# A change to a kernel

A Trainium2 kernel in raw Bass. Each change is traced through the code before it is run; then its result is given, and at the end why.

## The inputs

The reference program's inputs, by name, type and shape:

~~~text
dense_ctx: float32 [2048, 16]
ids: int32 [2048, 40]
tbl_0: float32 [125000, 64]
tbl_1: float32 [125000, 64]
tbl_2: float32 [125000, 64]
tbl_3: float32 [1000, 64]
tbl_4: float32 [1000, 64]
tbl_5: float32 [1250, 64]
tbl_6: float32 [1250, 64]
tbl_7: float32 [12500, 64]
tbl_8: float32 [1250, 64]
tbl_9: float32 [12500, 64]
tbl_10: float32 [1250, 64]
tbl_11: float32 [1250, 64]
tbl_12: float32 [1250, 64]
tbl_13: float32 [1250, 64]
tbl_14: float32 [1000, 64]
tbl_15: float32 [1000, 64]
tbl_16: float32 [12500, 64]
tbl_17: float32 [12500, 64]
tbl_18: float32 [12500, 64]
tbl_19: float32 [1000, 64]
tbl_20: float32 [1250, 64]
tbl_21: float32 [1250, 64]
tbl_22: float32 [12500, 64]
tbl_23: float32 [1250, 64]
tbl_24: float32 [1250, 64]
tbl_25: float32 [1000, 64]
tbl_26: float32 [12500, 64]
tbl_27: float32 [1250, 64]
tbl_28: float32 [1250, 64]
tbl_29: float32 [1000, 64]
tbl_30: float32 [1000, 64]
tbl_31: float32 [1000, 64]
tbl_32: float32 [1000, 64]
tbl_33: float32 [1000, 64]
tbl_34: float32 [1250, 64]
tbl_35: float32 [1250, 64]
tbl_36: float32 [1000, 64]
tbl_37: float32 [1000, 64]
tbl_38: float32 [1250, 64]
tbl_39: float32 [1000, 64]
W_top1: float32 [796, 512]
b_top1: float32 [512]
W_top2: float32 [512, 256]
b_top2: float32 [256]
W_top3: float32 [256, 1]
L0_rec_param: float32 [64, 780, 64]
~~~

## The kernel

This version passes the check below.

~~~python
from contextlib import ExitStack
import concourse.bass as bass
from concourse import mybir
F32 = mybir.dt.float32
F32R = mybir.dt.float32r
I32 = mybir.dt.int32
ALU = mybir.AluOpType
ACT = mybir.ActivationFunctionType
P = 128
E = 64
FIELDS = 40
BATCH = 2048
DENSE = 16
H1, H2 = 512, 256
TILES = FIELDS // 2
NB = 512
CHUNKS = BATCH // NB
BT = NB // P
UNITS = [(m, k) for m in range(TILES) for k in range(m + 1)]
NU = len(UNITS)
BLOCKS = [(u, jj, k == m) for u, (m, k) in enumerate(UNITS) for jj in ((0, 1) if k < m else (1,))]
NBLK = len(BLOCKS)
BLOCKS_OF = [[b for b, (v, _, _) in enumerate(BLOCKS) if v == u] for u in range(NU)]
IDX = FIELDS * BT
PIECE = 10
NPIECE = NBLK // PIECE
PW = PIECE * P
RAW_SLOTS, W_SLOTS = 2, 4
G_SLOTS = 10
Q_SLOTS = 5
T_SLOTS = 3
PROD_SLOTS = 10
LAG = 3
ZB = 64
ZT = -(-NBLK // ZB)
DENSE_ROW = 16
GROUPS = 4
SUMS = 2 * GROUPS
START = 1
HEAD_TILES = 4
HEAD_PIECES = 3
TOWER_AT = 15
HEAD_GATHERS = 10
POOL_FROM = 9
LAST = NU - TILES
LAST_BLOCK = BLOCKS_OF[LAST][0]
HEAD_AT = [LAST + 6 + 3 * t for t in range(HEAD_TILES)]
PREP_LEAD = 7
SUB_DELAY = 2
def pair(i, j):
    return i * FIELDS - i * (i + 1) // 2 + j - i - 1
def z_row(b):
    t, v = divmod(b, ZB)
    return t, 32 * (v % GROUPS) + 2 * (v // GROUPS)
def first_unit(m):
    return m * (m + 1) // 2
def units_through_piece(n):
    return BLOCKS[PIECE * (n + 1) - 1][0] + 1 if n >= 0 else 0
def sums_before(u):
    return -(-(BLOCKS_OF[u][-1] + 1) // SUMS) * SUMS if u >= 0 else 0
def prep_unit(m):
    return max(first_unit(s) for s in range(m) if m * m - s * s >= PREP_LEAD)
def prep_plan():
    transposes, splits = {}, {}
    for m in range(HEAD_TILES, TILES):
        transposes.setdefault(prep_unit(m), []).append(m)
        splits.setdefault(min(prep_unit(m) + SUB_DELAY, first_unit(m)), []).append(m)
    return transposes, splits
def pool_plan():
    gather_time, lead, tower_time = 20, 10, 48
    needed = {m: BLOCKS_OF[prep_unit(m)][0] for m in range(HEAD_TILES, TILES)}
    needed.update({TILES + t: LAST_BLOCK + 2 * (u - LAST) for t, u in enumerate(HEAD_AT)})
    needed.update({TILES + m: NBLK + tower_time + needed[m] for m in range(HEAD_TILES, HEAD_GATHERS)})
    tasks, start = [], float("inf")
    for m in reversed(range(HEAD_GATHERS, TILES + HEAD_GATHERS)):
        start = min(needed[m], start) - gather_time
        tasks.append((start - lead, "gather", m))
    for n in range(HEAD_PIECES, NPIECE):
        tasks.append((PIECE * (n - HEAD_PIECES) + 3, "split", n))
    return [(kind, n) for _, kind, n in sorted(tasks)]
def bilinear_tower(nc, tables, idx, dense_t, weights, w1z, b1c, w2p, b2c, w3c, out):
    prep_before, split_before = prep_plan()
    with ExitStack() as ctx:
        def sb(name, shape, dt=F32):
            return ctx.enter_context(nc.sbuf_tensor(name, shape, dt))
        def ps(name, shape):
            return ctx.enter_context(nc.psum_tensor(name, shape, F32))
        def sem(name):
            return ctx.enter_context(nc.semaphore(name))
        idx_now = sb("idx_now", [P, IDX], I32)
        rows = sb("rows", [P, G_SLOTS, BT, 2 * E])
        e_t = sb("e_t", [P, TILES, NB])
        q_even = sb("q_even", [P, Q_SLOTS, NB], F32R)
        q_odd = sb("q_odd", [P, Q_SLOTS, NB], F32R)
        w_raw = sb("w_raw", [P, RAW_SLOTS, PW])
        w_hi = sb("w_hi", [P, W_SLOTS, PW], F32R)
        w_lo = sb("w_lo", [P, W_SLOTS, PW], F32R)
        prod = sb("prod", [P, PROD_SLOTS, 2, NB])
        z_t = sb("z_t", [P, ZT, NB])
        w1 = sb("w1", [P, ZT, H1])
        w2 = sb("w2", [P, H1 // P, H2])
        w3 = sb("w3", [P, H2 // P])
        b1 = sb("b1", [P, H1 // P])
        b2 = sb("b2", [P, H2 // P])
        h1 = prod[:, 0:2, :, :].rearrange("p s a n -> p (s a) n")
        h2 = prod[:, 2, :, :]
        y = z_t[0:1, 0, :]
        dense = sb("dense", [DENSE, NB])
        ident = sb("ident", [P, P])
        strip = sb("strip", [P, 62])
        place = sb("place", [DENSE, 32])
        t_ps = [ps(f"t_ps{i}", [P, 2, NB]) for i in range(T_SLOTS)]
        z_ps = ps("z_ps", [P, NB])
        tr_ps = ps("tr_ps", [P, NB])
        consts = sem("consts")
        strip_written = sem("strip_written")
        idx_taken = sem("idx_taken")
        idx_in = sem("idx_in")
        mlp_in = sem("mlp_in")
        slot_reused = sem("slot_reused")
        gathered = [sem(f"gathered{i}") for i in range(G_SLOTS)]
        raw_in = [sem(f"raw_in{i}") for i in range(RAW_SLOTS)]
        dense_in = sem("dense_in")
        w_hi_ready = sem("w_hi_ready")
        w_lo_ready = sem("w_lo_ready")
        transposed = sem("transposed")
        q_hi_ready = sem("q_hi_ready")
        q_ready = sem("q_ready")
        t_ready = sem("t_ready")
        t_free = sem("t_free")
        summed = sem("summed")
        dense_placed = sem("dense_placed")
        z_copied = sem("z_copied")
        h1_ps = sem("h1_ps")
        h1_ready = sem("h1_ready")
        h2_ps = sem("h2_ps")
        h2_ready = sem("h2_ready")
        y_ps = sem("y_ps")
        y_ready = sem("y_ready")
        y_out = sem("y_out")
        block = ctx.enter_context(nc.Block())
        @block.sync
        def _(sp):
            def load_piece(c, n):
                cols = weights[:, (n % NPIECE) * PW:(n % NPIECE + 1) * PW]
                for half in range(2):
                    sp.dma_start(w_raw[E * half:E * half + E, n % RAW_SLOTS, :], cols).then_inc(
                        raw_in[n % RAW_SLOTS], 16)
            for n in range(RAW_SLOTS):
                load_piece(0, n)
            with sp.Fori(0, CHUNKS) as c:
                for n in range(RAW_SLOTS, NPIECE):
                    sp.wait_ge(w_lo_ready, c * NPIECE + n - RAW_SLOTS + 1)
                    load_piece(c, n)
                    if n == TOWER_AT:
                        with sp.If(c < 1):
                            for dst, src in ((b1[:, :], b1c), (b2[:, :], b2c), (w3[:, :], w3c),
                                             (w2[:, :, :], w2p), (w1[:, :, :], w1z)):
                                sp.dma_start(dst, src).then_inc(mlp_in, 16)
                with sp.If(c < CHUNKS - 1):
                    for n in range(NPIECE, NPIECE + RAW_SLOTS):
                        sp.wait_ge(w_lo_ready, c * NPIECE + n - RAW_SLOTS + 1)
                        load_piece(c, n)
        @block.gpsimd
        def _(pool):
            pool.dma_start(idx_now[:, :], idx[:, 0:IDX]).then_inc(idx_in, 16)
            nc.gpsimd.memset(ident[:, :], 0.0).then_inc(consts, 1)
            nc.gpsimd.memset(place[:, :], 0.0).then_inc(consts, 1)
            pool.wait_ge(consts, 2)
            nc.gpsimd.affine_select(out=ident[:, :], in_=ident[:, :], compare_op=ALU.not_equal, fill=1.0,
                                    base=0, pattern=[[-1, P]], channel_multiplier=1).then_inc(consts, 1)
            nc.gpsimd.affine_select(out=place[:, :], in_=place[:, :], compare_op=ALU.not_equal, fill=1.0,
                                    base=DENSE_ROW, pattern=[[-1, 32]], channel_multiplier=1).then_inc(consts, 1)
            def gather(c, m, slot_taken):
                slot = m % G_SLOTS
                if slot_taken:
                    pool.wait_ge(transposed, c * TILES + m - G_SLOTS + 1)
                    pool.sem_inc(slot_reused, 1)
                for f in range(2):
                    for t in range(BT):
                        col = ((m % TILES) * 2 + f) * BT + t
                        nc.gpsimd.indirect_dma_start(
                            out=rows[:, slot, t, E * f:E * f + E], out_offset=None, in_=tables[(m % TILES) * 2 + f],
                            in_offset=bass.IndirectOffsetOnAxis(ap=idx_now[:, col:col + 1], axis=0),
                        ).then_inc(gathered[slot], 16)
            def split(c, n):
                if n in (HEAD_PIECES, POOL_FROM):
                    pool.wait_ge(w_lo_ready, c * NPIECE + n)
                pool.wait_ge(w_hi_ready, c * NPIECE + n + 1)
                nc.gpsimd.tensor_tensor(w_lo[:, n % W_SLOTS, :], w_raw[:, n % RAW_SLOTS, :],
                                        w_hi[:, n % W_SLOTS, :].bitcast(F32), ALU.subtract).then_inc(w_lo_ready, 1)
            plan = pool_plan()
            turn = plan.index(("gather", TILES))
            pool.wait_ge(idx_in, 16)
            for m in range(HEAD_GATHERS):
                gather(0, m, False)
            with pool.Fori(0, CHUNKS) as c:
                for at, (kind, n) in enumerate(plan):
                    if at == turn:
                        with pool.If(c < CHUNKS - 1):
                            for slot in range(G_SLOTS):
                                pool.wait_ge(gathered[slot], (c + 1) * (TILES // G_SLOTS) * 2 * BT * 16)
                            pool.dma_start(idx_now[:, :], idx[:, bass.ds(nc.s_assert_within(c + 1, 1, CHUNKS - 1) * IDX, IDX)]).then_inc(idx_in, 16)
                            pool.wait_ge(idx_in, (c + 2) * 16)
                            pool.sem_inc(idx_taken, 1)
                    if kind == "split" and n < POOL_FROM:
                        with pool.If(c > 0):
                            split(c, n)
                    elif kind == "split":
                        split(c, n)
                    elif n < TILES:
                        gather(c, n, n >= G_SLOTS)
                    else:
                        with pool.If(c < CHUNKS - 1):
                            gather(c, n, True)
        @block.scalar
        def _(act):
            def round_weights(c, n, slot_taken):
                act.wait_ge(raw_in[n % RAW_SLOTS], (c * (NPIECE // RAW_SLOTS) + n // RAW_SLOTS + 1) * 32)
                if slot_taken:
                    act.wait_ge(t_ready, START + c * NU + units_through_piece(n - W_SLOTS))
                nc.scalar.activation(w_hi[:, n % W_SLOTS, :], w_raw[:, n % RAW_SLOTS, :],
                                     ACT.Copy).then_inc(w_hi_ready, 1)
            def prepare(c, m, slot_taken):
                act.wait_ge(transposed, c * TILES + m + 1)
                if m >= TILES:
                    act.wait_ge(t_free, c * NU + (LAST + m - TILES) + 1 + T_SLOTS)
                tile, slot = m % TILES, m % Q_SLOTS
                nc.scalar.activation(e_t[:, tile, :], tr_ps[:, :], ACT.Copy)
                if slot_taken:
                    act.wait_ge(t_ready, START + c * NU + first_unit(m - Q_SLOTS + 1))
                nc.scalar.activation(q_even[0:E, slot, :], tr_ps[0:E, :], ACT.Copy)
                nc.scalar.activation(q_odd[E:P, slot, :], tr_ps[E:P, :], ACT.Copy).then_inc(q_hi_ready, 1)
            def copy_z(c, t):
                if t < ZT - 1:
                    act.wait_ge(summed, START + c * NBLK + (t + 1) * ZB)
                else:
                    act.wait_ge(dense_placed, START + c + 1)
                nc.scalar.activation(z_t[:, t, :], z_ps[:, :], ACT.Copy).then_inc(z_copied, 1)
            def tower(c):
                act.wait_ge(mlp_in, 5 * 16)
                for h in range(H1 // P):
                    act.wait_ge(h1_ps, c * (H1 // P) + h + 1)
                    nc.scalar.activation(h1[:, h, :], t_ps[h // 2][:, h % 2, :], ACT.Relu,
                                         bias=b1[:, h:h + 1]).then_inc(h1_ready, 1)
                for h in range(H2 // P):
                    act.wait_ge(h2_ps, c * (H2 // P) + h + 1)
                    nc.scalar.activation(h2[:, h, :], t_ps[2][:, h, :], ACT.Relu,
                                         bias=b2[:, h:h + 1]).then_inc(h2_ready, 1)
                act.wait_ge(y_ps, c + 1)
                nc.scalar.activation(y, t_ps[2][0:1, 0, :], ACT.Copy).then_inc(y_ready, 1)
                act.wait_ge(y_ready, START + c + 1)
                act.dma_start(out[:, bass.ds(c * NB, NB)], y).then_inc(y_out, 16)
                act.wait_ge(y_out, (c + 1) * 16)
            act.sem_inc(z_copied, START)
            act.sem_inc(y_ready, START)
            for n in range(HEAD_PIECES):
                round_weights(0, n, False)
            prepare(0, 0, False)
            with act.Fori(0, CHUNKS) as c:
                act.wait_ge(dense_placed, START + c)
                act.dma_start(dense[:, :], dense_t[:, bass.ds(c * NB, NB)]).then_inc(dense_in, 16)
                for u, (m, k) in enumerate(UNITS):
                    if k == 0 and 0 < m < HEAD_TILES:
                        with act.If(c < 1):
                            prepare(c, m, False)
                    for tile in prep_before.get(u, ()):
                        prepare(c, tile, tile >= Q_SLOTS)
                    if u in HEAD_AT:
                        with act.If(c < CHUNKS - 1):
                            prepare(c, TILES + HEAD_AT.index(u), True)
                    for b in BLOCKS_OF[u]:
                        if b % PIECE == 0:
                            n = b // PIECE + HEAD_PIECES
                            if n < NPIECE:
                                round_weights(c, n, True)
                            elif n < NPIECE + HEAD_PIECES - 1:
                                with act.If(c < CHUNKS - 1):
                                    round_weights(c, n, True)
                    for b in BLOCKS_OF[max(u - LAG - 1, 0)]:
                        if u > LAG and b % ZB == ZB - 1:
                            copy_z(c, b // ZB)
                copy_z(c, ZT - 1)
                with act.If(c < CHUNKS - 1):
                    round_weights(c, NPIECE + HEAD_PIECES - 1, True)
                tower(c)
        @block.vector
        def _(dve):
            dve.sem_inc(t_free, T_SLOTS)
            nc.vector.memset(strip[:, :], 0.0).then_inc(strip_written, 1)
            dve.wait_ge(strip_written, 1)
            nc.vector.memset(strip[0:E, 30:31], 1.0).then_inc(strip_written, 1)
            nc.vector.memset(strip[E:P, 31:32], 1.0).then_inc(strip_written, 1)
            def remainders(c, m):
                tile, slot = m % TILES, m % Q_SLOTS
                dve.wait_ge(q_hi_ready, c * TILES + m + 1)
                nc.vector.tensor_tensor(q_even[E:P, slot, :], e_t[0:E, tile, :],
                                        q_even[0:E, slot, :].bitcast(F32), ALU.subtract)
                nc.vector.tensor_tensor(q_odd[0:E, slot, :], e_t[E:P, tile, :],
                                        q_odd[E:P, slot, :].bitcast(F32), ALU.subtract).then_inc(q_ready, 1)
            def split(c, n):
                dve.wait_ge(w_hi_ready, c * NPIECE + n + 1)
                nc.vector.tensor_tensor(w_lo[:, n % W_SLOTS, :], w_raw[:, n % RAW_SLOTS, :],
                                        w_hi[:, n % W_SLOTS, :].bitcast(F32), ALU.subtract).then_inc(w_lo_ready, 1)
            for n in range(HEAD_PIECES):
                split(0, n)
            remainders(0, 0)
            with dve.Fori(0, CHUNKS) as c:
                for u, (m, k) in enumerate(UNITS):
                    if k == 0 and 0 < m < HEAD_TILES:
                        with dve.If(c < 1):
                            remainders(c, m)
                    for tile in split_before.get(u, ()):
                        remainders(c, tile)
                    for b in BLOCKS_OF[u]:
                        n = b // PIECE + HEAD_PIECES
                        if b % PIECE == PIECE - 2 and n < POOL_FROM:
                            with dve.If(c < 1):
                                split(c, n)
                    dve.wait_ge(t_ready, START + c * NU + u + 1)
                    dve.wait_ge(summed, START + c * NBLK + sums_before(u - PROD_SLOTS))
                    dst, src = prod[:, u % PROD_SLOTS, :, :], t_ps[u % T_SLOTS]
                    if k < m:
                        nc.vector.tensor_tensor(dst, src[:, :, :],
                                                e_t[:, k, :].unsqueeze(1).broadcast_to([P, 2, NB]),
                                                ALU.mult).then_inc(t_free, 1)
                    else:
                        nc.vector.tensor_tensor(dst[0:E, 1, :], src[0:E, 1, :], e_t[0:E, k, :],
                                                ALU.mult).then_inc(t_free, 1)
                with dve.If(c < CHUNKS - 1):
                    dve.wait_ge(w_lo_ready, (c + 1) * NPIECE)
                    for n in range(NPIECE, NPIECE + HEAD_PIECES - 1):
                        split(c, n)
                    for m in range(TILES, TILES + HEAD_TILES):
                        remainders(c, m)
                    split(c, NPIECE + HEAD_PIECES - 1)
        @block.tensor
        def _(pe):
            for s in (t_ready, summed, dense_placed):
                pe.sem_inc(s, START)
            pe.wait_ge(consts, 4)
            pe.wait_ge(strip_written, 3)
            def transpose_tile(c, m, ps_taken):
                slot = m % G_SLOTS
                pe.wait_ge(gathered[slot], (c * (TILES // G_SLOTS) + m // G_SLOTS + 1) * 2 * BT * 16)
                if ps_taken:
                    pe.wait_ge(q_hi_ready, c * TILES + m)
                for t in range(BT):
                    last = nc.tensor.transpose(tr_ps[:, P * t:P * t + P], rows[:, slot, t, :], ident[:, :])
                last.then_inc(transposed, 1)
            def bilinear(c, u):
                m, k = UNITS[u]
                if k == 0:
                    pe.wait_ge(q_ready, c * TILES + m + 1)
                pe.wait_ge(t_free, c * NU + u + 1)
                if u == 2:
                    pe.wait_ge(y_ready, START + c)
                for b in BLOCKS_OF[u]:
                    _, jj, _ = BLOCKS[b]
                    n, o = b // PIECE, b % PIECE * P
                    if b % PIECE == 0:
                        pe.wait_ge(w_lo_ready, c * NPIECE + n + 1)
                    q = (q_even, q_odd)[jj][:, m % Q_SLOTS, :]
                    dst = t_ps[u % T_SLOTS][:, jj, :]
                    nc.tensor.matmul(dst, w_hi[:, n % W_SLOTS, o:o + P], q, start=True, stop=False)
                    last = nc.tensor.matmul(dst, w_lo[:, n % W_SLOTS, o:o + P], q, start=False, stop=True)
                last.then_inc(t_ready, 1)
            def sum_group(c, first):
                group = list(range(first, first + SUMS))
                if BLOCKS[first][2]:
                    group[:2] = first + 1, first
                if first % ZB == 0:
                    pe.wait_ge(z_copied, START + c * ZT + first // ZB)
                pe.wait_ge(t_free, c * NU + BLOCKS[first + SUMS - 1][0] + 1 + T_SLOTS)
                for b in group:
                    last = sum_halves(b)
                last.then_inc(summed, SUMS)
            def sum_halves(b):
                u, jj, half = BLOCKS[b]
                t, v = divmod(b, ZB)
                g, r = v % GROUPS, v // GROUPS
                last_block = min(NBLK, (t + 1) * ZB) - 1
                K = E if half else P
                dense_follows = t == ZT - 1 and g == 0
                return nc.tensor.matmul(z_ps[32 * g:32 * g + 32, :], strip[0:K, 30 - 2 * r:62 - 2 * r],
                                        prod[0:K, u % PROD_SLOTS, jj, :], start=r == 0,
                                        stop=b > last_block - GROUPS and not dense_follows)
            def tower(c):
                nc.tensor.matmul(z_ps[0:32, :], place[:, :], dense[:, :], start=False, stop=True).then_inc(
                    dense_placed, 1)
                for t in range(ZT):
                    pe.wait_ge(z_copied, START + c * ZT + t + 1)
                    for h in range(H1 // P):
                        last = nc.tensor.matmul(t_ps[h // 2][:, h % 2, :], w1[:, t, P * h:P * h + P], z_t[:, t, :],
                                                start=t == 0, stop=t == ZT - 1)
                        if t == ZT - 1:
                            last.then_inc(h1_ps, 1)
                for k in range(H1 // P):
                    pe.wait_ge(h1_ready, c * (H1 // P) + k + 1)
                    for h in range(H2 // P):
                        last = nc.tensor.matmul(t_ps[2][:, h, :], w2[:, k, P * h:P * h + P], h1[:, k, :],
                                                start=k == 0, stop=k == H1 // P - 1)
                        if k == H1 // P - 1:
                            last.then_inc(h2_ps, 1)
                for k in range(H2 // P):
                    pe.wait_ge(h2_ready, c * (H2 // P) + k + 1)
                    last = nc.tensor.matmul(t_ps[2][0:1, 0, :], w3[:, k:k + 1], h2[:, k, :],
                                            start=k == 0, stop=k == H2 // P - 1)
                last.then_inc(y_ps, 1)
            transpose_tile(0, 0, False)
            with pe.Fori(0, CHUNKS) as c:
                done = 0
                for u, (m, k) in enumerate(UNITS):
                    if k == 0 and 0 < m < HEAD_TILES:
                        with pe.If(c < 1):
                            transpose_tile(c, m, True)
                    for tile in prep_before.get(u, ()):
                        transpose_tile(c, tile, True)
                    if u in HEAD_AT:
                        with pe.If(c < CHUNKS - 1):
                            transpose_tile(c, TILES + HEAD_AT.index(u), True)
                    bilinear(c, u)
                    while done < NBLK and BLOCKS[done + SUMS - 1][0] <= u - LAG:
                        sum_group(c, done)
                        done += SUMS
                pe.wait_ge(mlp_in, 5 * 16)
                pe.wait_ge(dense_in, (c + 1) * 16)
                for b in range(done, NBLK, SUMS):
                    sum_group(c, b)
                tower(c)
def kernel(**inputs):
    import numpy as np
    import concourse.bacc as bacc
    from concourse.bass_utils import run_bass_kernel_spmd
    tables = [np.ascontiguousarray(inputs[f"tbl_{f}"]) for f in range(FIELDS)]
    ids = np.asarray(inputs["ids"]).reshape(CHUNKS, BT, P, FIELDS)
    idx = np.ascontiguousarray(ids.transpose(2, 0, 3, 1).reshape(P, CHUNKS * IDX))
    order = []
    for u, jj, half in BLOCKS:
        m, k = UNITS[u]
        j = 2 * m + jj
        order += [pair(2 * k, j), pair(2 * k, j) if half else pair(2 * k + 1, j)]
    weights = np.ascontiguousarray(np.asarray(inputs["L0_rec_param"])[:, order, :].reshape(E, NBLK * P))
    w_top1 = np.asarray(inputs["W_top1"])
    w1z = np.zeros((ZT, P, H1), w_top1.dtype)
    for b, (u, jj, half) in enumerate(BLOCKS):
        t, r = z_row(b)
        w1z[t, r] = w_top1[order[2 * b]]
        if not half:
            w1z[t, r + 1] = w_top1[order[2 * b + 1]]
    w1z[ZT - 1, DENSE_ROW:DENSE_ROW + DENSE] = w_top1[FIELDS * (FIELDS - 1) // 2:]
    arrays = {
        "idx": idx,
        "dense_t": np.ascontiguousarray(np.asarray(inputs["dense_ctx"]).T),
        "weights": weights,
        "w1z": np.ascontiguousarray(w1z.transpose(1, 0, 2)),
        "b1c": np.ascontiguousarray(np.asarray(inputs["b_top1"]).reshape(H1 // P, P).T),
        "w2p": np.ascontiguousarray(np.asarray(inputs["W_top2"]).reshape(H1 // P, P, H2).transpose(1, 0, 2)),
        "b2c": np.ascontiguousarray(np.asarray(inputs["b_top2"]).reshape(H2 // P, P).T),
        "w3c": np.ascontiguousarray(np.asarray(inputs["W_top3"]).reshape(H2 // P, P).T),
    }
    nc = bacc.Bacc("TRN2", target_bir_lowering=False, num_devices=1)
    def dram(name, a):
        return nc.dram_tensor(name, a.shape, mybir.dt.from_np(a.dtype), kind="ExternalInput").ap()
    table_aps = [dram(f"tbl_{f}", a) for f, a in enumerate(tables)]
    aps = {name: dram(name, a) for name, a in arrays.items()}
    out = nc.dram_tensor("y_out_dram", (1, BATCH), F32, kind="ExternalOutput").ap()
    bilinear_tower(nc, table_aps, aps["idx"], aps["dense_t"], aps["weights"], aps["w1z"], aps["b1c"], aps["w2p"],
                   aps["b2c"], aps["w3c"], out)
    arrays.update({f"tbl_{f}": a for f, a in enumerate(tables)})
    r = run_bass_kernel_spmd(nc, [arrays], core_ids=[0])
    return r.results[0]["y_out_dram"].reshape(BATCH, 1)
~~~

## The check

Each version is built for the chip and then run in the instruction-level simulator with its race detector on. The run must end, and the outputs must be finite and agree with the reference within bounds. A version can fail by a data race, a semaphore race, a deadlock, NaN or inf, wrong values, a read of memory that it has not written, or a refusal by the build. The simulator fills memory that was never written with NaN and refuses most reads of bytes that still belong to an earlier tile. The race detector takes semaphore waits and drains, with what follows from them, as order. Queue order serves between TensorE's matmuls and transposes, except in the row-tile case below; on another engine it does not order a compute instruction's write after an earlier compute instruction's read, whatever the distance. It also counts as data races, when nothing orders them, two engines on one PSUM bank and 32-partition quadrant, reads included; two matmuls from different row tiles of one tiling mode into one bank and quadrant; and two Pool instructions in which different Q7 cores both read or both write the same 16 partitions, the cores being counted from each operand's start partition. A wait on an engine's compute instruction covers its earlier compute instructions. Most reads of SBUF or PSUM bytes last written under another tensor's name are refused, padding included.

## Change 1, to the kernel above

~~~diff
--- before.py
+++ after.py
@@ -45,7 +45,7 @@
 LAST = NU - TILES
 LAST_BLOCK = BLOCKS_OF[LAST][0]
 HEAD_AT = [LAST + 6 + 3 * t for t in range(HEAD_TILES)]
-PREP_LEAD = 7
+PREP_LEAD = 12
 SUB_DELAY = 2
 def pair(i, j):
     return i * FIELDS - i * (i + 1) // 2 + j - i - 1
~~~

### Trace

1. The diff has one hunk: `PREP_LEAD` goes from 7 to 12. It feeds only `prep_unit(m)`, which sets the units in `prep_before` and `split_before` (PE, ACT and DVE work on `tr_ps`, `e_t`, `q_even`, `q_odd`; semaphores `transposed`, `q_hi_ready`, `q_ready`), and `needed` in `pool_plan` (order of gathers against splits on Pool). No shape, buffer size, slot count or wait formula changes.

2. New values, from `max(first_unit(s) for s in range(m) if m * m - s * s >= PREP_LEAD)`:
   - m=4: s=3 gives 16-9=7, now too small; s=2 gives 12. Unit 6 becomes first_unit(2)=3.
   - m=5: s=4 gives 9, too small; s=3 gives 16. Unit 10 becomes 6.
   - m=6: s=5 gives 11, too small; s=4 gives 20. Unit 15 becomes 10.
   - m=7: s=6 gives 13, so unit 21 both times. For larger m, s=m-1 gives 2m-1, at least 15, so nothing moves up to m=19 (unit 171).
   
   The DVE positions `min(prep_unit(m) + SUB_DELAY, first_unit(m))` move 8 to 5, 12 to 8 and 17 to 12 for m=4, 5, 6. The `max` is never over an empty range, so Python builds the plan.

3. Pool plan: is it still well formed? `needed` for m=4..6 enters only through `TILES + m`, so tiles 24 to 26 may be gathered somewhat earlier. `start = min(needed[m], start) - gather_time` still falls as m falls, so gathers stay in tile order, and `plan.index(("gather", TILES))` still finds an entry. This can move next-chunk gathers among splits. Whether that matters depends on a first chunk that gets that far.

4. Order of tiles in chunk 0. Tiles 1, 2, 3 are handled by `if k == 0 and 0 < m < HEAD_TILES` under `c < 1`, at units 1, 3 and 6. Formerly tile 4 came at unit 6, after tile 3 in the same trip. Now `prep_before[3]` is [4], so the tile order is 0, 1, 2, 4, 3, 5, and so on. The question is whether the counting waits tolerate tile 4 ahead of tile 3.

5. PE by hand, c=0:
   - Before the loop, `transpose_tile(0, 0, False)`: `transposed`=1.
   - u=0: bilinear, `t_ready` = 1+1 = 2.
   - u=1: `transpose_tile(0, 1, True)` waits `q_hi_ready` >= 1; `transposed`=2; then bilinear.
   - u=2: bilinear; its wait `y_ready` >= START+0 = 1 is met by ACT's initial `act.sem_inc(y_ready, START)`. `t_ready`=4.
   - u=3: `transpose_tile(0, 2, True)` waits `q_hi_ready` >= 2; `transposed`=3. Next, `transpose_tile(0, 4, True)` executes `pe.wait_ge(q_hi_ready, c * TILES + m)`, that is >= 4. Its gather is in slot 4, loaded before the loop, so that first wait can be met.

6. Who can raise `q_hi_ready` to 4? Its only increment is at the end of `prepare` on ACT. `prepare(0, 0)`, `prepare(0, 1)` and `prepare(0, 2)` give 3. At u=3 ACT then runs `prepare(0, 4, False)`, whose first line is `act.wait_ge(transposed, c * TILES + m + 1)`, >= 5. `transposed` is incremented only by PE's transposes and stands at 3. PE needs a fourth `prepare`; ACT needs a fifth transpose. Neither moves.

7. Could another queue break the pair? DVE at u=3 can do `remainders(0, 2)` (needs `q_hi_ready` >= 3), then waits `t_ready` >= 1+3+1 = 5, while PE left it at 4. Pool's gathers of tiles 10 to 12 need `transposed` >= 1 to 3; tile 13 needs 4 and stops. SP only loads weight pieces and the tower's constants. None of them increments `transposed` or `q_hi_ready`, so the cycle closes.

8. Is anything wrong met earlier? Up to u=3 the PE, ACT and DVE streams are unchanged: the same transposes into `tr_ps` guarded by `q_hi_ready`, and the same copies. The moved Pool work concerns tiles 24 to 26, whose slots wait on `transposed` values of at least 15. The inserted PE transpose never starts writing `tr_ps`, so it makes no bank conflict, and `remainders(0, 4)` at u=5 is never reached, so it reads no stale `e_t`. Every operand is the same instruction form as before, so hardware legality does not change.

9. Weighing: the PE/ACT cycle at unit 3 of chunk 0 does not depend on timing, and the possible Pool reordering lies behind it. The forecast is a deadlock, with PE waiting for `q_hi_ready` >= 4 at 3 and ACT waiting for `transposed` >= 5 at 3.

Verdict before the run: it deadlocks (chance of passing: 2 in 100).

### Result

The version deadlocked.

~~~text
DeadlockException: Deadlock detected!
simulate(): machine quiescent with 16 timeline(s) still parked — deadlock:
  Core 0: PE waits for ACT, ACT waits for PE.
  The program has branches, so an instruction said to be still to come may never run.
  Core 0: PE is stuck at I-3465 (Matmult, kernel.py:349): q_hi_ready (Sem122) is 3 and must be >= 4. ACT I-1415 (Activation, kernel.py:233) adds 1 on each pass of its loop, and ACT is stuck in that loop at I-1431; 22 more instructions would add to it.
  Core 0: ACT is stuck at I-1431 (Activation, kernel.py:229): transposed (Sem121) is 3 and must be >= 5. PE I-3410 (Matmult, kernel.py:349) adds 1 on each pa
~~~

## Trying a fix

Steps 5 and 6 found it: PE I-3465 is the transpose of tile 4 held at q_hi_ready 3 of 4, ACT I-1431 its prepare held at transposed 3 of 5. The new PREP_LEAD exposed prep_unit, which needs a floor at tile 3's unit, 6; there head tiles go first.

~~~diff
--- before.py
+++ after.py
@@ -60,5 +60,5 @@
     return -(-(BLOCKS_OF[u][-1] + 1) // SUMS) * SUMS if u >= 0 else 0
 def prep_unit(m):
-    return max(first_unit(s) for s in range(m) if m * m - s * s >= PREP_LEAD)
+    return max(first_unit(s) for s in range(HEAD_TILES - 1, m) if s < HEAD_TILES or m * m - s * s >= PREP_LEAD)
 def prep_plan():
     transposes, splits = {}, {}
~~~

Tiles 4 and 5 now follow tile 3 at unit 6 and tile 6 stands at unit 10, so every count rises in tile order. DVE splits fall at 8, 8 and 12. The new risk is tile 5 reusing Q slot 0 early, but its wait needs only unit 0, and tile 6 needs units 0 to 2. Gather starts in pool_plan stay as they were, since later tiles bind them. A pass is very likely. Chance of passing: 95 in 100.

The patched version passed the check.

The run confirms that nothing else in the check failed with tiles 4 and 5 after tile 3 at unit 6; the patched version was not run on a chip. The patch cures the cycle by restoring tile order and adds no wait. It gives up tile 4's move, which returns to unit 6, and keeps those of tiles 5 and 6. Issuing head tile 3 ahead of tile 4 at unit 3 on PE and ACT, with DVE's remainders in the same order, is another place, not run.

## Why change 1 failed

The rule comes from the code: `transposed` and `q_hi_ready` count tiles without naming them, so their waits can be met only if PE and ACT both take tiles in index order. `PREP_LEAD = 7` protected this by placing tile 4 at unit 6, where the head block for tile 3 stands before the `prep_before` loop in both streams.

A chip would hang too (not run): the Trainium skill's page on debugging hangs lists unsatisfiable semaphore waits as a cause.

The trace in hindsight. Steps 4 to 6 decided it.

Steps 3, 8 and 9 are false about Pool. Step 3 says tiles 24 to 26 "may be gathered somewhat earlier"; step 8 speaks of "the moved Pool work"; step 9 of "possible Pool reordering". Recounted, starts for tiles 29, 28 and 27 are 492, 472 and 452. Tile 26's `needed` falls from 473 to 464, still above 452, so its start stays 432; tiles 25 and 24 stay at 412 and 392. The plan is unchanged, in the patched version too.

Step 7 is also false where it has Pool stop at tile 13: in the plan the split of piece 9 (time 63) comes between the gathers of tiles 10 (50) and 11 (70), and in chunk 0 it waits for `w_lo_ready` >= 9, which stands at 3 because DVE would split piece 3 only at unit 5. Pool stops there, and this does not touch the PE/ACT cycle.

The result settles the closed cycle of step 7.

To carry over. When a constant moves work whose waits are counts by tile index, list the resulting tile order on each engine, including tiles issued by a separate first-chunk branch, and check that it is still ascending.
